# A change to a kernel

A Trainium2 kernel in raw Bass. Each change is traced through the code before it is run; then its result is given, and at the end why.

## The inputs

From the reference program:

~~~python
kernel_name = 'mk_decoder_postln_d1_seqx_r4_cb35d7'
~~~

The reference program's inputs, by name, type and shape:

~~~text
x: float32 [4, 1024, 256]
ctx_1024: float32 [4, 64, 256]
L0_attn_W_in: float32 [512, 256]
L0_attn_conv_w: float32 [256, 1, 5]
L0_attn_conv_b: float32 [256]
L0_attn_a_param: float32 [256]
L0_attn_W_out: float32 [256, 256]
L0_attn_ln_w: float32 [256]
L0_attn_ln_b: float32 [256]
L0_xattn_Wq: float32 [256, 256]
L0_xattn_Wk: float32 [256, 256]
L0_xattn_Wv: float32 [256, 256]
L0_xattn_gru_wih: float32 [768, 256]
L0_xattn_gru_whh: float32 [768, 256]
L0_xattn_gru_bih: float32 [768]
L0_xattn_gru_bhh: float32 [768]
L0_xattn_slot_norm_w: float32 [256]
L0_xattn_input_norm_w: float32 [256]
L0_ffn_gate_w: float32 [8, 256]
L0_ffn_expert_w: float32 [8, 256, 256]
~~~

## The kernel

This version passes the check below. Parts that the changes do not touch are left out, as marked.

~~~python
from contextlib import ExitStack
import concourse.bass as bass
from concourse import mybir
ALU = mybir.AluOpType
ACT = mybir.ActivationFunctionType
F32 = mybir.dt.float32
F32R = mybir.dt.float32r
I32 = mybir.dt.int32
AX_X = mybir.AxisListType.X
P = 128
BANK = 512
EPS_LN = 1e-5
EPS_RMS = 1e-6
EPS_ATTN = 1e-6
B = 4
ITERS = 3
RSQRT_SEED = 0x5F3759DF
PASSES = ((0, 0), (1, 0), (0, 1))
def decoder_layer(nc, x, xT, ctxT, vecs, w_inT, w_outT, wq, wkT, wvT, wihT, whhT, gateT, expertT,
                  lnw, lnb, ident_in, order_in, out, x1_dram):
    TOK, D = x.shape
    M = ctxT.shape[1] // B
    T = TOK // B
    C = D // P
    J = T // BANK
    TJ = BANK // P
    NT = T // P
    G3 = wihT.shape[1]
    E = gateT.shape[1]
# ... lines 30 to 34 left out
    U = J * C
    SCALE = float(D) ** -0.5
    ROW = D + 2
    REGION = P + TOK
    NS = E + 1
    CW = P + NS
    NTL = TOK // P + E - 1
    TG = 3
    NG = NTL // TG
# ... lines 44 to 50 left out
    rows = nc.dram_tensor("sorted_rows", (E * REGION + P, ROW), F32, kind="Internal").ap()
# ... lines 52 to 55 left out
    with root:
        def space(stack, side=None):
            def sb(name, shape, dt=F32):
                return stack.enter_context(nc.sbuf_tensor(name, shape, dt, side=side))
            return sb
        def sem(name):
            return root.enter_context(nc.semaphore(name))
        sb = space(root)
        psum = root.enter_context(nc.psum_tensor("psum", [P, 8, BANK], F32))
        slots = [sb("slots_hi", [P, C, B, T], F32R), sb("slots_lo", [P, C, B, T], F32R)]
        full = sb("slots_full", [P, C, B, T])
# ... lines 67 to 72 stand in the diff
        order = sb("order", [P, E])
        epsc = sb("epsc", [P, 3])
        consts_in, consts_set = sem("consts_in"), sem("consts_set")
        s_hi, s_lo, sq_done, ssum_done = sem("s_hi"), sem("s_lo"), sem("sq_done"), sem("ssum_done")
        def col(c, i):
            return vec[:, c, i:i + 1]
        def rsqrt_steps(eng, link, v, y, t, eps):
            link(eng.tensor_scalar(v, v, eps, None, ALU.add))
            link(eng.tensor_scalar(t.bitcast(I32), v.bitcast(I32), 1, None, ALU.logical_shift_right))
            link(eng.tensor_scalar(y.bitcast(I32), t.bitcast(I32), -1, RSQRT_SEED, ALU.mult, ALU.add))
            for _ in range(3):
# ... lines 84 to 94 left out
        w1_in = sem("w1_in")
        pad_set, pad_saved = sem("pad_set"), sem("pad_saved")
        pad = gru[:, 2 * B - 1, 0:ROW]
        x_in = [sem(f"x_in_{i}") for i in range(2)]
        xt_in = sem("xt_in")
        gate_mm, val_mm, gate_ev, val_ev = sem("gate_mm"), sem("val_mm"), sem("gate_ev"), sem("val_ev")
        tap_act, tap_pool, conv = sem("tap_act"), sem("tap_pool"), sem("conv")
        gated, scanned = sem("gated"), sem("scanned")
        out_mm, res_done, xb_done = sem("out_mm"), sem("res_done"), sem("xb_done")
        bn1, agg1, bn2, agg2, mul_done, add_done = (
            sem("bn1"), sem("agg1"), sem("bn2"), sem("agg2"), sem("mul_done"), sem("add_done"))
        ln_ln, ln_rs, ln_nm, n1_done, n2_done = (
            sem("ln_ln"), sem("ln_rs"), sem("ln_nm"), sem("n1_done"), sem("n2_done"))
        x1_saved, x1_T, x1_ev = sem("x1_saved"), sem("x1_T"), sem("x1_ev")
        ctx_in, w2_in, w4_in = sem("ctx_in"), sem("w2_in"), sem("w4_in")
        ctx_sq, ctx_ms, ctx_ln, ctx_rs, ctx_n = (
            sem("ctx_sq"), sem("ctx_ms"), sem("ctx_ln"), sem("ctx_rs"), sem("ctx_n"))
        k_mm, k_ev, v_mm, v_ev = sem("k_mm"), sem("k_ev"), sem("v_mm"), sem("v_ev")
        fold_mm, fold_ev, fold_hi, fold_lo = sem("fold_mm"), sem("fold_ev"), sem("fold_hi"), sem("fold_lo")
        vp_mm, vp_hi, vp_lo, wh_hi, wh_lo = sem("vp_mm"), sem("vp_hi"), sem("vp_lo"), sem("wh_hi"), sem("wh_lo")
        bias_set, fold_zero = sem("bias_set"), sem("fold_zero")
# ... lines 116 to 143 left out
        gat = sbg("gathered", [P, 4 * TG, ROW])
# ... lines 145 to 181 left out
        with nc.Block() as block:
            @block.sync
            def _(sp):
# ... lines 185 to 228 left out
            def _(act):
# ... lines 230 to 342 left out
            def _(pool):
# ... lines 344 to 398 left out
            def _(pe):
# ... lines 400 to 486 left out
            def _(dve):
# ... lines 488 to 561 left out
                def second(b):
                    for j in range(J):
# ... lines 564 to 567 left out
                        dve.wait_ge(n1_done, NT * b + TJ * (j + 1))
# ... lines 569 to 571 left out
                        dve.tensor_tensor(part, part, xt[:, tiles(j), :], ALU.add).then_inc(add_done, 1)
# ... lines 573 to 606 left out
        prep.close()
        p1.close()
        score_mm, topped, exped, inverted = sem("score_mm"), sem("topped"), sem("exped"), sem("inverted")
        stack_hi, stack_lo, d_mm, d_ln, d_rd = sem("stack_hi"), sem("stack_lo"), sem("d_mm"), sem("d_ln"), sem("d_rd")
        attn_done, at_hi, at_lo = sem("attn_done"), sem("at_hi"), sem("at_lo")
        r_mm, hn_mm, xn_mm, z_mm = sem("r_mm"), sem("hn_mm"), sem("xn_mm"), sem("z_mm")
        r_act, z_act, n_act, t_dve, t2_dve = sem("r_act"), sem("z_act"), sem("n_act"), sem("t_dve"), sem("t2_dve")
        d_pool, e_dve, s_dve = sem("d_pool"), sem("e_dve"), sem("s_dve")
        ss_hi, ss_lo, ss_mm, ss_ln, rstd_done = (
            sem("ss_hi"), sem("ss_lo"), sem("ss_mm"), sem("ss_ln"), sem("rstd_done"))
# ... lines 617 to 629 stand in the diff
            sem("var_done"), sem("ln_done"), sem("rs_done"), sem("nm_done"), sem("idx_done"), sem("out_ready"))
        out_saved = [sem(f"out_saved_{r}") for r in range(4)]
        late = ExitStack()
# ... lines 633 to 639 stand in the diff
        cum4 = [sbl(f"cum4_{i}", [P, E, TJ + 1]) for i in range(2)]
        late.close()
        tmp = ExitStack()
        sb4 = space(tmp)
# ... lines 644 to 654 left out
        ones_f = sb4("ones_f", [P, P])
# ... lines 656 to 660 left out
        reset8 = sb4("reset8", [P, E, NT + 1])
        reset4 = sb4("reset4", [P, E, TJ + 1])
# ... lines 663 to 668 left out
        PAIRS = ITERS * 2
        QU = 2 * U
        NB = 2 * J
# ... lines 672 to 688 stand in the diff
        def row_slot(n):
            return n % (3 * NT)
        def table(r, w):
# ... lines 692 to 698 left out
        t_base, t_off, t_dup = (gru[:, 7, i * NTL:(i + 1) * NTL].bitcast(I32) for i in range(1, 4))
# ... lines 700 to 711 left out
        def block_of(i):
            return i // J, blk(i % J)
# ... lines 714 to 716 left out
            return t[:].rearrange("p (j n) -> p j n", j=J)
        with nc.Block() as block:
            @block.sync
# ... lines 720 to 727 stand in the diff
                sp.wait_ge(ss_mm, NB * PAIRS)
                sp.wait_ge(ss_lo, NB * PAIRS)
                sp.wait_ge(ssum_done, NB * PAIRS)
                for i in range(NB + 2):
                    load_x1(i)
                sp.wait_ge(tile_mm, 2 * NT)
                sp.dma_start(ew, chunks(expertT)).then_inc(ew_in, 16)
# ... lines 735 to 748 stand in the diff
                def mean_squares(f, m):
                    n = NB * f + m
                    h, j = m // J, m % J
                    pe.wait_ge(ss_lo, n + 1)
                    if m == 0 and f > 0:
                        pe.wait_ge(d_ln, f)
                    for d in range(2):
                        last = pe.matmul(psum[:, S_B + j, :], mean_h[h][:], ssp[d][:, n % 2, :],
# ... lines 757 to 762 stand in the diff
                    for j in range(J):
                        todo = [(h, c, w, d) for h in range(2) for c in range(C) for w, d in PASSES]
                        for i, (h, c, w, d) in enumerate(todo):
# ... lines 766 to 769 left out
                def sums(f):
                    pe.wait_ge(stack_lo, f + 1)
                    for j in range(J):
                        for d in range(2):
                            last = pe.matmul(psum[:, S_B + j, :], ones_h[:], stack[d][:, blk(j)],
                                             start=d == 0, stop=d == 1)
# ... lines 776 to 782 stand in the diff
                def token_tile(n):
                    b, i = n // NT, n // TJ
# ... lines 785 to 804 stand in the diff
                        last = pe.matmul(psum[:, BANK_OF[n], c * CW:(c + 1) * CW], full[:, c, b, tok_cols],
                                         eyeg[:, c, :], start=True, stop=True)
                    last.then_inc(tile_mm, 1)
# ... lines 808 to 820 stand in the diff
                    h, j, c = place(q)
                    b, u = seq(k, h), QU * k + q
                    between = between or {}
                    def hidden(gate):
                        return [(wh[w][:, i, gate * D + c * P:gate * D + (c + 1) * P], slots[d][:, i, b, blk(j)])
                                for i in range(C) for w, d in PASSES]
                    def update(gate):
                        return [(vp[w][:, b, gate * D + c * P:gate * D + (c + 1) * P],
                                 at[(2 * k + h) % 3][:, blk(j)]) for w in range(2)]
                    def run(bank, pairs, start=True, stop=True):
                        for i, (w, d) in enumerate(pairs):
                            last = pe.matmul(psum[:, bank, :], w, d, start=start and i == 0,
                                             stop=stop and i == len(pairs) - 1)
                        return last
                    if u > 1:
                        pe.wait_ge(r_act, u - 1)
                    run(R_B + u % 2, hidden(0), stop=False)
                    if q % U == 0:
                        pe.wait_ge(at_lo, 2 * k + h + 1)
                    run(R_B + u % 2, update(0), start=False).then_inc(r_mm, 1)
                    if "R" in between:
                        between["R"]()
                    if u > 0:
                        pe.wait_ge(t_dve, u)
                    run(HN_B, hidden(2)).then_inc(hn_mm, 1)
                    if "HN" in between:
                        between["HN"]()
                    if u > 0:
                        pe.wait_ge(t2_dve, u)
                    run(XN_B, update(2)).then_inc(xn_mm, 1)
                    if "XN" in between:
                        between["XN"]()
                    if u > 1:
# ... lines 854 to 862 stand in the diff
                        last = pe.transpose(psum[:, i % 2, c * P:(c + 1) * P],
                                            gat[:, i % (4 * TG), c * P:(c + 1) * P], ident[:])
                    last.then_inc(turn_mm, 1)
                def expert(i):
# ... lines 867 to 869 left out
                    off = pe.value_load(t_off[0:1, i:i + 1], min_val=0, max_val=(E - 1) * D)
                    for c in range(C):
                        last = pe.matmul(psum[:, 2 + i % 6, 0:D], wT[:, i % TG, c, :], ew[:, c, bass.ds(off, D)],
# ... lines 873 to 878 left out
                for m in range(NB):
                    mean_squares(0, m)
                scores(0)
                sums(0)
                mean_squares(1, 0)
                mean_squares(1, 1)
                def first_squares(f):
                    mean_squares(f, 0)
                    mean_squares(f, 1)
# ... lines 888 to 921 stand in the diff
                turn(1)
                for i in range(NTL):
                    expert(i)
# ... lines 925 to 927 left out
            def _(act):
# ... lines 929 to 934 left out
                def rms(f):
# ... lines 936 to 939 left out
                    act.activation(pair_banks(inv), psum[:, S_B:S_B + J, :], ACT.Ln,
                                   bias=epsc[:, 0:1]).then_inc(ss_ln, 1)
                    act.wait_ge(ss_ln, f + 1)
# ... lines 943 to 947 left out
                def normaliser(f):
                    act.wait_ge(d_mm, f + 1)
                    act.preload_act_table_set("natural_log_exp_and_others")
                    act.activation(pair_banks(inv), psum[:, S_B:S_B + J, :], ACT.Ln,
                                   bias=epsc[:, 1:2]).then_inc(d_ln, 1)
                    act.wait_ge(d_ln, f + 1)
                    act.activation(inv[:], inv[:], ACT.Exp, scale=-1.0).then_inc(d_rd, 1)
                def r_gate(k, q):
                    c, u = q % C, QU * k + q
                    act.wait_ge(r_mm, u + 1)
                    if u > 2:
                        act.wait_ge(s_dve, u - 2)
                    act.activation(X(u), psum[:, R_B + u % 2, :], ACT.Sigmoid,
                                   bias=brz[:, c, 0:1]).then_inc(r_act, 1)
# ... lines 962 to 965 left out
                def z_gate(k, q):
                    c, u = q % C, QU * k + q
                    act.wait_ge(z_mm, u + 1)
                    if u > 2:
                        act.wait_ge(s_dve, u - 2)
                    act.activation(Z(u), psum[:, Z_B + u % 2, :], ACT.Sigmoid,
                                   bias=brz[:, c, 1:2]).then_inc(z_act, 1)
                def squares(k, m):
                    h, j = m // J, m % J
                    act.wait_ge(s_dve, QU * k + C * (m + 1))
                    act.wait_ge(ssum_done, NB * (k + 2) + m)
                    act.activation(sqb[:], full[:, :, seq(k, h), blk(j)], ACT.Square).then_inc(sq_done, 1)
                def row(n):
                    act.wait_ge(score_ev, n + 1)
                    if n >= 3 * NT:
                        act.wait_ge(row_out[0], 16 * NT)
                    wide = psum[:, BANK_OF[n], 0:C * CW].rearrange("p (c w) -> p c w", c=C)[:, :, 0:P]
                    act.activation(rowb[:, row_slot(n), 0:D].rearrange("p (c w) -> p c w", c=C), wide, ACT.Identity,
                                   bias=scs[:, n, E:E + 1]).then_inc(row_ev, 1)
                def row_square(n):
                    act.wait_ge(row_ev, n + 1)
                    if n > 0:
                        act.wait_ge(sq_ev, n)
                    act.activation(junk[:], rowb[:, row_slot(n), 0:D], ACT.Square,
                                   accum_out=ssq[:, n:n + 1]).then_inc(sq_ev, 1)
# ... lines 991 to 1020 left out
                for k in range(LAST):
                    later, prev = k + 2 < PAIRS, k > 0
# ... lines 1023 to 1050 left out
                    if later:
# ... lines 1052 to 1057 left out
                    z_gate(k, 6)
                    if later:
                        squares(k, 2)
# ... lines 1061 to 1077 stand in the diff
                        row_square(second)
                    if third is not None:
                        row(third)
                    z_gate(LAST, q)
                    if third is not None:
                        row_square(third)
                    if fourth is not None:
                        row(fourth)
                        row_square(fourth)
# ... lines 1087 to 1103 left out
            def _(pool):
                def difference(k, q):
                    h, j, c = place(q)
                    u = QU * k + q
                    pool.wait_ge(n_act, u + 1)
                    if u > 1:
                        pool.wait_ge(e_dve, u - 1)
                    pool.tensor_tensor(DF(u), full[:, c, seq(k, h), blk(j)], X(u), ALU.subtract).then_inc(d_pool, 1)
                def add_squares(k, m):
# ... lines 1113 to 1116 left out
                    pool.tensor_tensor(square_sum(f, m), sqb[:, 0, :], sqb[:, 1, :], ALU.add).then_inc(ssum_done, 1)
# ... lines 1118 to 1125 left out
                def add_x1(i):
                    b, cols = block_of(i)
                    pool.wait_ge(x1_in3[i % 2], 16 * (i // 2 + 1))
                    pool.wait_ge(s_dve, UL - QU + C * (i + 1))
                    pool.tensor_tensor(full[:, :, b, cols], full[:, :, b, cols], x1b[:, i % 2],
                                       ALU.add).then_inc(w_add, 1)
                def send_row(n, g):
                    pool.wait_ge(dest_set, g + 1)
                    pool.wait_ge(side_set, 2 * (g + 1))
                    pool.wait_ge(row_ev, n + 1)
                    pool.indirect_dma_start(rows[:], bass.IndirectOffsetOnAxis(dest[:, n:n + 1], 0),
                                            rowb[:, row_slot(n), :], None, bounds_check=E * REGION - 1,
                                            oob_is_err=False).then_inc(row_out[g], 16)
# ... lines 1139 to 1154 left out
                pool.memset(ones_f[:], 1.0).then_inc(rc_set, 1)
                pool.memset(reset8[:], 1.0).then_inc(rc_set, 1)
                pool.memset(reset4[:], 1.0).then_inc(rc_set, 1)
                pool.wait_ge(rc_set, 9)
                pool.tensor_scalar(tri[:], tri[:], 0.0, None, ALU.is_ge).then_inc(rc_set, 1)
                pool.memset(reset8[:, :, 0:1], 0.0).then_inc(rc_set, 1)
                pool.memset(reset4[:, :, 0:1], 0.0).then_inc(rc_set, 1)
# ... lines 1162 to 1164 left out
                for k in range(LAST):
                    later, prev = k + 2 < PAIRS, 0 < k
# ... lines 1167 to 1170 left out
                    difference(k, 1)
                    if prev:
                        low(k - 1, 3, 1)
                    for m in range(3):
                        difference(k, 2 * m + 2)
                        if later:
                            add_squares(k, m)
                            low(k, m, 0)
                        difference(k, 2 * m + 3)
                        if later:
# ... lines 1181 to 1211 stand in the diff
                    pool.wait_ge(out_saved[r], 16 * TG * len(range(r, NG, 4)))
            @block.vector
            def _(dve):
# ... lines 1215 to 1236 left out
                def attention(f):
# ... lines 1238 to 1241 left out
                    for h in range(2):
# ... lines 1243 to 1249 left out
                        dve.tensor_tensor(a[other, :], sc[mine, :], a[mine, :].bitcast(F32),
                                          ALU.subtract).then_inc(at_lo, 1)
                def hidden_part(k, q):
                    c, u = q % C, QU * k + q
                    dve.wait_ge(r_act, u + 1)
                    dve.wait_ge(hn_mm, u + 1)
                    dve.scalar_tensor_tensor(out=X(u), in0=psum[:, HN_B, :], scalar=col(c, V_BHH + 2), in1=X(u),
                                             op0=ALU.add, op1=ALU.mult).then_inc(t_dve, 1)
                def input_part(k, q):
                    u = QU * k + q
                    dve.wait_ge(t_dve, u + 1)
                    dve.wait_ge(xn_mm, u + 1)
                    dve.tensor_tensor(X(u), psum[:, XN_B, :], X(u), ALU.add).then_inc(t2_dve, 1)
                def candidate(k, q):
                    hidden_part(k, q)
                    input_part(k, q)
                def mix(k, q):
# ... lines 1267 to 1272 left out
                    dve.tensor_tensor(full[:, c, seq(k, h), blk(j)], X(u), Z(u), ALU.add).then_inc(s_dve, 1)
                def high(k, m):
                    h, j = m // J, m % J
                    dve.wait_ge(s_dve, QU * k + C * (m + 1))
                    dve.tensor_copy(slots[0][:, :, seq(k, h), blk(j)],
                                    full[:, :, seq(k, h), blk(j)]).then_inc(s_hi, 1)
                def settle(k, q):
                    mix(k, q)
                    if q % C == C - 1 and k + 2 < PAIRS:
                        high(k, q // C)
                def gate_centre():
                    dve.wait_ge(g_mean, 1)
                    gm = psum[:, S_B, 0:E].rearrange("p (a n) -> p a n", a=1).broadcast_to([P, C, E])
                    dve.tensor_tensor(eyeg[:, :, P:P + E], eyeg[:, :, P:P + E], gm, ALU.subtract).then_inc(g_set, 1)
                def score(n):
                    dve.wait_ge(tile_mm, n + 1)
                    halves = psum[:, BANK_OF[n], 0:C * CW].rearrange("p (c w) -> p w c", c=C)[:, P:CW, :]
                    dve.reduce_sum(scs[:, n, :], halves, AX_X).then_inc(score_ev, 1)
                def choose(g):
                    t0, n = GROUPS[g]
                    link = Chain(dve, route, 7 * g)
                    points, r, v = scs[:, t0:t0 + n, 0:E], rt[:, 0:n, :], mx[:, 0, 0:n]
                    h1, c1 = hot(g), cum(g)
                    def each(a):
                        return a.rearrange("p (t n) -> p t n", n=1).broadcast_to([P, n, E])
                    ranked = order[:].rearrange("p (t n) -> p t n", t=1).broadcast_to([P, n, E])
                    dve.wait_ge(score_ev, t0 + n)
                    link(dve.reduce_max(v, points, AX_X))
                    link(dve.tensor_tensor(r, points, each(v), ALU.is_ge))
                    link(dve.tensor_tensor(r, r, ranked, ALU.mult))
                    link(dve.reduce_max(v, r, AX_X))
                    link(dve.tensor_tensor(h1[:, :, 1:1 + n].rearrange("p e t -> p t e"), r, each(v), ALU.is_equal))
                    if g == 0:
                        dve.wait_ge(rc_set, 14)
# ... lines 1307 to 1313 stand in the diff
                    t0, n = GROUPS[g]
                    v = rt[:].rearrange("p t e -> p (t e)")[:, 0:E * n].rearrange("p (e t) -> p e t", e=E)
                    dve.wait_ge(rank_mm, g + 1)
                    dve.tensor_tensor(v, rank_rows(g), hot(g)[:, :, 1:1 + n], ALU.mult).then_inc(dest_step, 1)
                    dve.wait_ge(dest_step, 2 * g + 1)
                    dve.reduce_sum(mx[:, 1, 0:n], v.rearrange("p e t -> p t e"), AX_X).then_inc(dest_step, 1)
                    dve.wait_ge(dest_step, 2 * g + 2)
                    dve.tensor_copy(dest[:, t0:t0 + n], mx[:, 1, 0:n]).then_inc(dest_set, 1)
# ... lines 1322 to 1333 stand in the diff
                    dve.wait_ge(s_dve, UL + QU - C + c + 1)
                    dve.tensor_tensor(full[:, c, b, cols], full[:, c, b, cols], x1b[:, 1, c, :],
                                      ALU.add).then_inc(w_last, 1)
                def add_ident(c):
                    dve.wait_ge(ew_in, 16)
                    part = ew[:, c].rearrange("p (e d) -> p e d", d=D)[:, :, c * P:(c + 1) * P]
                    eye = ident[:].rearrange("p (a n) -> p a n", a=1).broadcast_to([P, E, P])
                    dve.scalar_tensor_tensor(out=part, in0=eye, scalar=2.0, in1=part, op0=ALU.mult,
                                             op1=ALU.add).then_inc(ew_id, 1)
                def tile_table():
# ... lines 1344 to 1349 left out
                    dve.wait_ge(cnt_mm, 1)
# ... lines 1351 to 1369 left out
                    dve.tensor_scalar(t_base, t_first, float(P), None, ALU.add).then_inc(base_set, 1)
# ... lines 1371 to 1381 left out
                def variance(g):
                    dve.wait_ge(agg, TG * (g + 1))
                    dve.tensor_tensor(mv3[:, g % 2, :, 1], mv3[:, g % 2, :, 1], ring_part(g, D),
                                      ALU.add).then_inc(var_done, 1)
                def out_index(g):
                    if g >= 4:
                        dve.wait_ge(out_saved[g % 4], 16 * TG * (g // 4))
                    dve.tensor_tensor(oidx[:, g % 4, :], ring_part(g, D + 1).bitcast(I32),
                                      t_dup[:, TG * g:TG * (g + 1)], ALU.add).then_inc(idx_done, 1)
# ... lines 1391 to 1405 left out
                for k in range(LAST):
                    later, prev = k + 2 < PAIRS, k > 0
                    candidate(k, 0)
                    if k > 0:
                        settle(k - 1, QU - 1)
                    candidate(k, 1)
                    settle(k, 0)
                    if prev:
# ... lines 1414 to 1419 stand in the diff
                    if later:
                        ss_low(k + 2, 0)
                    candidate(k, 4)
                    weights(k + 1)
                    settle(k, 3)
                    candidate(k, 5)
                    settle(k, 4)
                    if later:
                        ss_low(k + 2, 1)
# ... lines 1429 to 1512 stand in the diff
                        statistics(i)
                    variance(g)
                    out_index(g)
                    offset(g)
        tmp.close()
        p2.close()
_NAMES = ['x', 'xT', 'ctxT', 'vecs', 'w_inT', 'w_outT', 'wq', 'wkT', 'wvT', 'wihT', 'whhT', 'gateT', 'expertT',
          'lnw', 'lnb', 'ident', 'order']
def kernel(x, ctx_1024, L0_attn_W_in, L0_attn_conv_w, L0_attn_conv_b, L0_attn_a_param, L0_attn_W_out, L0_attn_ln_w,
# ... lines 1522 to 1530 left out
    rows = x_.reshape(-1, d)
# ... lines 1532 to 1560 left out
~~~

## The check

Each version is built for the chip and then run in the instruction-level simulator with its race detector on. The run must end, and the outputs must be finite and agree with the reference within bounds. A version can fail by a data race, a semaphore race, a deadlock, NaN or inf, wrong values, a read of memory that it has not written, or a refusal by the build. The simulator fills memory that was never written with NaN and refuses most reads of bytes that still belong to an earlier tile. The race detector takes semaphore waits and drains, with what follows from them, as order. Queue order serves between TensorE's matmuls and transposes, except in the row-tile case below; on another engine it does not order a compute instruction's write after an earlier compute instruction's read, whatever the distance. It also counts as data races, when nothing orders them, two engines on one PSUM bank and 32-partition quadrant, reads included; two matmuls from different row tiles of one tiling mode into one bank and quadrant; and two Pool instructions in which different Q7 cores both read or both write the same 16 partitions, the cores being counted from each operand's start partition. A wait on an engine's compute instruction covers its earlier compute instructions. Most reads of SBUF or PSUM bytes last written under another tensor's name are refused, padding included.

## Change 1, to the kernel above

~~~diff
--- before.py
+++ after.py
@@ -67,6 +67,9 @@
         gru = sb("gru", [P, 2 * B, BANK])
         vec = sb("vec", [P, C, NV])
         ident = sb("ident", [P, P])
+        over_means = ExitStack()
+        scs = space(over_means)("token_scores", [P, B * NT, NS])
+        over_means.close()
         mean_h = [sb(f"mean_half{h}", [P, P], F32R) for h in range(2)]
         ones_h = sb("ones_halves", [P, P], F32R)
         mean_f = sb("mean_f", [P, P])
@@ -617,13 +620,14 @@
         rc_set, gw_in, eye_set, g_mean, g_set = (
             sem("rc_set"), sem("gw_in"), sem("eye_set"), sem("g_mean"), sem("g_set"))
         x1_in3 = [sem(f"x1_in3_{r}") for r in range(2)]
-        w_add, w_last, ew_in, ew_id = sem("w_add"), sem("w_last"), sem("ew_in"), sem("ew_id")
+        w_add, w_mid, w_last, ew_in, ew_id = sem("w_add"), sem("w_mid"), sem("w_last"), sem("ew_in"), sem("ew_id")
         tile_mm, score_ev, row_ev, sq_ev = sem("tile_mm"), sem("score_ev"), sem("row_ev"), sem("sq_ev")
         route, rank_mm, dest_step, dest_set, side_set = (
             sem("route"), sem("rank_mm"), sem("dest_step"), sem("dest_set"), sem("side_set"))
-        row_out = [sem(f"row_out_{g}") for g in range(5)]
+        row_out = [sem(f"row_out_{g}") for g in range(6)]
         cnt_mm, tab, base_set, more_set = sem("cnt_mm"), sem("tab"), sem("base_set"), sem("more_set")
         gat_in = [sem(f"gat_in_{r}") for r in range(4)]
+        gat_first = [sem(f"gat_first_{i}") for i in range(3)]
         turn_mm, turn_ev, y_mm, bn_done, agg = (
             sem("turn_mm"), sem("turn_ev"), sem("y_mm"), sem("bn_done"), sem("agg"))
         var_done, ln_done, rs_done, nm_done, idx_done, out_ready = (
@@ -633,7 +637,6 @@
         sbl = space(late)
         rowb = sbl("row_block", [P, 3 * NT, ROW])
         x1b = sbl("x1_block", [P, 2, C, BANK])
-        scs = sbl("token_scores", [P, B * NT, NS])
         hot8 = [sbl(f"hot8_{i}", [P, E, NT + 1]) for i in range(2)]
         cum8 = [sbl(f"cum8_{i}", [P, E, NT + 1]) for i in range(2)]
         hot4 = [sbl(f"hot4_{i}", [P, E, TJ + 1]) for i in range(2)]
@@ -672,17 +675,19 @@
         LAST = PAIRS - 1
         UL = QU * LAST
         ew = full[:, :, 0:2, :].rearrange("p c b t -> p c (b t)")
-        GROUPS = ((0, NT), (NT, NT), (2 * NT, NT), (3 * NT, TJ), (3 * NT + TJ, TJ))
+        GROUPS = ((0, NT), (NT, NT), (2 * NT, TJ), (2 * NT + TJ, TJ), (3 * NT, TJ), (3 * NT + TJ, TJ))
         NGRP = len(GROUPS)
-        BANK_OF = (6, 7, 6, 7, 6, 7, 6, 7, 6, 7, 6, 6, 7, 6, 7, 6, 7, 6, 6, 7, 6, 7, 6, 7, 7, 0, 1, 2, 5, 7, 0, 1)
-        BEFORE = (None, None, 0, 1, 2, 3, 4, 5, 6, 7, 8, 10, None, 11, 12, 13, 14, 15, 17, None, 18, 19, 20, 21, 23,
-                  None, None, None, None, 24, 25, 26)
-        RANK_B = (7, 7, 6, 4, 6)
+        BANK_OF = (6, 7, 6, 7, 6, 7, 6, 7, 7, 6, 7, 6, 7, 6, 7, 6, 6, 7, 6, 7, 7, 6, 7, 6, 6, 7, 6, 7, 0, 1, 2, 5)
+        BEFORE = (None, None, 0, 1, 2, 3, 4, 5, 7, None, 8, 9, 10, 11, 12, 13, 15, None, 16, 17, 19, None, 20, 21,
+                  23, None, 24, 25, None, None, None, None)
+        DEST_BEFORE = {9: 1, 17: 3, 21: 5, 25: 7}
+        RANK_B = (6, 7, 6, 7, 4, 6)
+        RANK_BEFORE = (7, 15, 19, 23, None, 27)
         CNT_B = 3
         def hot(g):
-            return hot8[g % 2] if g < 3 else hot4[g % 2]
+            return hot8[g] if g < 2 else hot4[g % 2]
         def cum(g):
-            return cum8[g % 2] if g < 3 else cum4[g % 2]
+            return cum8[g] if g < 2 else cum4[g % 2]
         def rank_rows(g):
             n = GROUPS[g][1]
             return psum[:, RANK_B[g], 0:E * n].rearrange("p (e t) -> p e t", e=E)
@@ -720,8 +725,10 @@
             def _(sp):
                 def load_x1(i):
                     b, cols = block_of(i)
-                    if i >= 2:
+                    if 2 <= i < 5:
                         sp.wait_ge(w_add, i - 1)
+                    if i >= 5:
+                        sp.wait_ge(w_mid, i - 4)
                     sp.dma_start(x1b[:, i % 2], x1_f[:, :, b, cols]).then_inc(x1_in3[i % 2], 16)
                 sp.wait_ge(rc_set, 9)
                 sp.dma_start(eyeg[:, :, P:P + E], chunks(gateT)).then_inc(gw_in, 16)
@@ -735,14 +742,19 @@
                 for i in range(NB + 2, 2 * NB):
                     load_x1(i)
                 sp.wait_ge(base_set, 1)
+                def row_of(i):
+                    return sp.value_load(t_base[0:1, i:i + 1], min_val=0, max_val=E * REGION)
+                first_rows = [row_of(i) for i in range(TG)]
                 for g, (_, n) in enumerate(GROUPS):
                     sp.wait_ge(row_out[g], 16 * n)
-                for g in range(NG):
+                for i in range(TG):
+                    sp.dma_start(gat[:, i, :], rows[bass.ds(first_rows[i], P), :]).then_inc(gat_first[i], 16)
+                for g in range(1, NG):
                     if g >= 4:
                         sp.wait_ge(turn_mm, TG * (g - 3))
                         sp.wait_ge(idx_done, g - 3)
                     for i in range(TG * g, TG * (g + 1)):
-                        at_row = sp.value_load(t_base[0:1, i:i + 1], min_val=0, max_val=E * REGION)
+                        at_row = row_of(i)
                         sp.dma_start(gat[:, i % (4 * TG), :], rows[bass.ds(at_row, P), :]).then_inc(gat_in[g % 4], 16)
             @block.tensor
             def _(pe):
@@ -757,6 +769,8 @@
                                          start=h == 0 and d == 0, stop=h == 1 and d == 1)
                     last.then_inc(ss_mm, 1)
                 def scores(f):
+                    if f == 1:
+                        pe.wait_ge(g_set, 1)
                     pe.wait_ge(s_hi, NB * f + NB)
                     pe.wait_ge(s_lo, NB * f + NB)
                     pe.wait_ge(ss_ln, f + 1)
@@ -776,7 +790,7 @@
                     last.then_inc(d_mm, 1)
                 def gate_mean():
                     pe.wait_ge(gw_in, 16)
-                    pe.wait_ge(d_ln, PAIRS)
+                    pe.wait_ge(ss_ln, 2)
                     for c in range(C):
                         last = pe.matmul(psum[:, S_B, 0:E], mean_f[:], eyeg[:, c, P:P + E], start=c == 0, stop=c == C - 1)
                     last.then_inc(g_mean, 1)
@@ -785,20 +799,24 @@
                     if n == 0:
                         pe.wait_ge(g_set, 1)
                         pe.wait_ge(eye_set, C)
-                    if i < 2 * B - 1:
+                    if i < 3:
                         pe.wait_ge(w_add, i + 1)
+                    elif i < 2 * B - 1:
+                        pe.wait_ge(w_mid, i - 2)
                     else:
                         pe.wait_ge(w_last, C)
                     if BEFORE[n] is not None:
                         pe.wait_ge(score_ev, BEFORE[n] + 1)
                         pe.wait_ge(row_ev, BEFORE[n] + 1)
-                    if n in (12, 19):
-                        pe.wait_ge(dest_step, 1 if n == 12 else 3)
-                    if n in (25, 26):
-                        pe.wait_ge(r_act, UL + QU - 26 + n)
-                    if n == 27:
+                    if n in DEST_BEFORE:
+                        pe.wait_ge(dest_step, DEST_BEFORE[n])
+                    if n < 2:
+                        pe.wait_ge(d_ln, PAIRS)
+                    if n in (28, 29):
+                        pe.wait_ge(r_act, UL + QU - 29 + n)
+                    if n == 30:
                         pe.wait_ge(z_act, UL + QU - 1)
-                    if n == 28:
+                    if n == 31:
                         pe.wait_ge(t2_dve, UL + QU)
                     tok_cols = slice((n % NT) * P, (n % NT + 1) * P)
                     for c in range(C):
@@ -808,13 +826,11 @@
                 def ranks(g):
                     n = GROUPS[g][1]
                     pe.wait_ge(route, 7 * (g + 1))
-                    if g < 3:
-                        pe.wait_ge(score_ev, (10, 17, 23)[g])
-                        pe.wait_ge(row_ev, (10, 17, 23)[g])
-                    if g == 3:
+                    if g == 4:
                         pe.wait_ge(t_dve, UL + QU)
-                    if g == 4:
-                        pe.wait_ge(dest_step, 5)
+                    else:
+                        pe.wait_ge(score_ev, RANK_BEFORE[g])
+                        pe.wait_ge(row_ev, RANK_BEFORE[g])
                     pe.matmul(rank_rows(g), tri[:], hot(g)[:, :, 1:1 + n], start=True, stop=False)
                     pe.matmul(rank_rows(g), ones_f[:], cum(g)[:, :, 0:n], start=False, stop=True).then_inc(rank_mm, 1)
                 def unit(k, q, between=None):
@@ -854,9 +870,11 @@
                         pe.wait_ge(z_act, u - 1)
                     run(Z_B + u % 2, hidden(1) + update(1)).then_inc(z_mm, 1)
                 def turn(i):
-                    if i % TG == 0:
-                        g = i // TG
-                        pe.wait_ge(gat_in[g % 4], 16 * TG * (g // 4 + 1))
+                    g = i // TG
+                    if g == 0:
+                        pe.wait_ge(gat_first[i], 16)
+                    elif i % TG == 0:
+                        pe.wait_ge(gat_in[g % 4], 16 * TG * (g // 4 + (g % 4 > 0)))
                     if i > 1:
                         pe.wait_ge(turn_ev, i - 1)
                     for c in range(C):
@@ -888,34 +906,39 @@
                 for k in range(LAST):
                     unit(k, 0)
                     unit(k, 1, {"XN": lambda: mean_squares(k + 1, 2)})
-                    unit(k, 2, {"R": lambda: mean_squares(k + 1, 3)})
+                    unit(k, 2, {"R": lambda: mean_squares(k + 1, 3), "XN": lambda: None if k else gate_mean()})
                     scores(k + 1)
                     unit(k, 3)
                     unit(k, 4)
                     unit(k, 5, {"XN": lambda: sums(k + 1)})
                     unit(k, 6)
-                    unit(k, 7, {"R": (lambda: first_squares(k + 2)) if k + 2 < PAIRS else gate_mean})
-                unit(LAST, 0, {"R": lambda: token_tile(0), "HN": lambda: token_tile(1), "XN": lambda: token_tile(2)})
+                    if k + 2 < PAIRS:
+                        unit(k, 7, {"R": lambda: first_squares(k + 2)})
+                def tile(n):
+                    return lambda: token_tile(n)
+                unit(LAST - 1, 7, {"R": tile(0), "HN": tile(1), "XN": tile(2)})
                 token_tile(3)
-                unit(LAST, 1, {"R": lambda: token_tile(4), "HN": lambda: token_tile(5), "XN": lambda: token_tile(6)})
+                unit(LAST, 0, {"R": tile(4), "HN": tile(5), "XN": tile(6)})
                 token_tile(7)
-                unit(LAST, 2, {"R": lambda: token_tile(8), "HN": lambda: token_tile(9), "XN": lambda: token_tile(10)})
-                ranks(0)
-                unit(LAST, 3, {"R": lambda: token_tile(11), "HN": lambda: token_tile(12), "XN": lambda: token_tile(13)})
+                unit(LAST, 1, {"HN": lambda: ranks(0), "XN": tile(8)})
+                token_tile(9)
+                token_tile(10)
+                unit(LAST, 2, {"R": tile(11), "HN": tile(12), "XN": tile(13)})
                 token_tile(14)
-                unit(LAST, 4, {"R": lambda: token_tile(15), "HN": lambda: token_tile(16), "XN": lambda: token_tile(17)})
-                ranks(1)
-                unit(LAST, 5, {"R": lambda: token_tile(18), "HN": lambda: token_tile(19)})
-                token_tile(20)
-                unit(LAST, 6, {"R": lambda: token_tile(21), "HN": lambda: token_tile(22), "XN": lambda: token_tile(23)})
-                unit(LAST, 7, {"HN": lambda: ranks(2), "XN": lambda: token_tile(24)})
-                for n in range(25, 4 * NT):
+                token_tile(15)
+                unit(LAST, 3, {"HN": lambda: ranks(1), "XN": tile(16)})
+                token_tile(17)
+                unit(LAST, 4, {"R": tile(18), "HN": tile(19)})
+                unit(LAST, 5, {"R": lambda: ranks(2), "HN": tile(20), "XN": tile(21)})
+                token_tile(22)
+                unit(LAST, 6, {"R": tile(23)})
+                unit(LAST, 7, {"R": lambda: ranks(3), "HN": tile(24), "XN": tile(25)})
+                for n in range(26, 4 * NT):
                     token_tile(n)
-                    if n == 27:
-                        ranks(3)
                 ranks(4)
+                ranks(5)
                 pe.wait_ge(z_act, UL + QU)
-                pe.matmul(psum[:, CNT_B, 0:E], ones_f[:], cum(4)[:, :, TJ], start=True, stop=True).then_inc(cnt_mm, 1)
+                pe.matmul(psum[:, CNT_B, 0:E], ones_f[:], cum(5)[:, :, TJ], start=True, stop=True).then_inc(cnt_mm, 1)
                 pe.wait_ge(more_set, 1)
                 pe.wait_ge(ew_id, C)
                 turn(0)
@@ -1061,17 +1084,26 @@
                     r_gate(k, 7)
                     if later:
                         ss_high(k + 2, 2)
+                    else:
+                        act.wait_ge(d_mm, PAIRS)
+                        act.wait_ge(at_lo, 2 * PAIRS)
+                        row(0)
+                        row_square(0)
                     n_gate(k, 7)
+                    if not later:
+                        row(1)
                     z_gate(k, 7)
-                act.wait_ge(d_mm, PAIRS)
-                act.wait_ge(at_lo, 2 * PAIRS)
+                row_square(1)
+                row(2)
+                row_square(2)
                 for q, (first, second, third, fourth) in enumerate((
-                        (0, 1, 2, 3), (4, 5, 6, 7), (8, 9, 10, None), (11, 12, 13, 14), (15, 16, 17, None),
-                        (18, 19, None, 20), (21, 22, 23, None), (None, None, 24, None))):
+                        (3, 4, 5, 6), (7, None, 8, None), (9, 10, 11, 12), (13, 14, 15, 16),
+                        (17, 18, None, 19), (None, None, None, 20), (21, 22, 23, None), (None, None, None, 24))):
                     r_gate(LAST, q)
                     if first is not None:
                         row(first)
-                        row(second)
+                        if second is not None:
+                            row(second)
                         row_square(first)
                     n_gate(LAST, q)
                     if second is not None:
@@ -1181,31 +1213,14 @@
                             low(k, m, 1)
                         else:
                             add_x1(m)
+                group_of = [g for g, (_, n) in enumerate(GROUPS) for _ in range(n)]
                 difference(LAST, 0)
-                add_x1(3)
-                difference(LAST, 1)
-                difference(LAST, 2)
-                add_x1(4)
-                difference(LAST, 3)
-                for n in range(0, 3):
-                    send_row(n, 0)
-                difference(LAST, 4)
-                add_x1(5)
-                send_row(3, 0)
-                send_row(4, 0)
-                difference(LAST, 5)
-                for n in range(5, 8):
-                    send_row(n, 0)
-                difference(LAST, 6)
-                add_x1(6)
-                send_row(8, 1)
-                send_row(9, 1)
-                difference(LAST, 7)
-                for n in range(10, 16):
-                    send_row(n, 1)
-                for g in range(2, NGRP):
-                    for n in range(GROUPS[g][0], GROUPS[g][0] + GROUPS[g][1]):
-                        send_row(n, g)
+                sent = 0
+                for q, n in ((1, 1), (2, 4), (3, 4), (4, 4), (5, 4), (6, 4), (7, 11)):
+                    difference(LAST, q)
+                    for i in range(sent, sent + n):
+                        send_row(i, group_of[i])
+                    sent = sent + n
                 for i in range(NTL):
                     send_out(i)
                 for r in range(4):
@@ -1307,7 +1322,7 @@
                         link(dve.tensor_scalar(h1[:, :, 0], region[:], 1.0 / P, None, ALU.mult))
                     else:
                         link(dve.tensor_copy(h1[:, :, 0], cum(g - 1)[:, :, GROUPS[g - 1][1]]))
-                    flat = [a.rearrange("p e t -> p (e t)") for a in (c1[:], (reset8 if g < 3 else reset4)[:], h1[:])]
+                    flat = [a.rearrange("p e t -> p (e t)") for a in (c1[:], (reset8 if g < 2 else reset4)[:], h1[:])]
                     link(dve.tensor_tensor_scan(out=flat[0], data0=flat[1], data1=flat[2], initial=0.0,
                                                 op0=ALU.mult, op1=ALU.add))
                 def destinations(g):
@@ -1322,12 +1337,18 @@
                 def side(g):
                     t0, n = GROUPS[g]
                     s0 = row_slot(t0)
-                    if g >= 3:
+                    if g >= 4:
                         dve.wait_ge(row_out[0], 16 * NT)
                     dve.tensor_copy(rowb[:, s0:s0 + n, D + 1].bitcast(I32), tok[:, t0:t0 + n]).then_inc(side_set, 1)
                     dve.wait_ge(sq_ev, t0 + n)
                     dve.tensor_scalar(rowb[:, s0:s0 + n, D], ssq[:, t0:t0 + n], EPS_LN / D, EPS_LN * EPS_LN,
                                       ALU.mult, ALU.add).then_inc(side_set, 1)
+                def add_x1(i):
+                    b, cols = block_of(i)
+                    dve.wait_ge(x1_in3[i % 2], 16 * (i // 2 + 1))
+                    dve.wait_ge(s_dve, UL - QU + C * (i + 1))
+                    dve.tensor_tensor(full[:, :, b, cols], full[:, :, b, cols], x1b[:, i % 2],
+                                      ALU.add).then_inc(w_mid, 1)
                 def add_last(c):
                     b, cols = block_of(2 * B - 1)
                     dve.wait_ge(x1_in3[1], 64)
@@ -1414,6 +1435,8 @@
                         ss_low(k + 1, 3)
                     candidate(k, 2)
                     settle(k, 1)
+                    if k == 0:
+                        gate_centre()
                     tops(k + 1)
                     candidate(k, 3)
                     settle(k, 2)
@@ -1429,84 +1452,94 @@
                     candidate(k, 6)
                     settle(k, 5)
                     attention(k + 1)
-                    candidate(k, 7)
-                    settle(k, 6)
                     if later:
+                        candidate(k, 7)
+                        settle(k, 6)
                         ss_low(k + 2, 2)
-                gate_centre()
+                hidden_part(LAST - 1, 7)
                 score(0)
+                input_part(LAST - 1, 7)
+                score(1)
+                settle(LAST - 1, 6)
+                score(2)
                 hidden_part(LAST, 0)
-                score(1)
-                input_part(LAST, 0)
-                settle(LAST - 1, QU - 1)
-                score(2)
                 score(3)
                 score(4)
-                hidden_part(LAST, 1)
+                input_part(LAST, 0)
+                settle(LAST - 1, 7)
+                add_x1(3)
                 score(5)
-                input_part(LAST, 1)
-                settle(LAST, 0)
                 score(6)
                 score(7)
                 choose(0)
+                hidden_part(LAST, 1)
+                side(0)
+                destinations(0)
+                input_part(LAST, 1)
+                settle(LAST, 0)
                 score(8)
+                score(9)
                 hidden_part(LAST, 2)
-                score(9)
+                score(10)
+                score(11)
                 input_part(LAST, 2)
                 settle(LAST, 1)
-                score(10)
-                side(0)
-                destinations(0)
-                score(11)
-                hidden_part(LAST, 3)
+                add_x1(4)
                 score(12)
-                input_part(LAST, 3)
-                settle(LAST, 2)
                 score(13)
                 score(14)
                 score(15)
+                choose(1)
+                hidden_part(LAST, 3)
+                destinations(1)
+                input_part(LAST, 3)
+                settle(LAST, 2)
+                side(1)
+                score(16)
+                score(17)
                 hidden_part(LAST, 4)
-                score(16)
+                score(18)
                 input_part(LAST, 4)
-                choose(1)
                 settle(LAST, 3)
-                score(17)
-                side(1)
-                destinations(1)
-                score(18)
+                add_x1(5)
+                score(19)
+                choose(2)
                 hidden_part(LAST, 5)
-                score(19)
+                destinations(2)
                 input_part(LAST, 5)
                 settle(LAST, 4)
+                side(2)
                 score(20)
                 score(21)
+                score(22)
                 hidden_part(LAST, 6)
-                score(22)
+                score(23)
                 input_part(LAST, 6)
                 settle(LAST, 5)
-                score(23)
-                add_ident(0)
-                choose(2)
+                add_x1(6)
+                choose(3)
                 hidden_part(LAST, 7)
+                side(3)
+                destinations(3)
                 input_part(LAST, 7)
                 settle(LAST, 6)
-                side(2)
-                destinations(2)
                 add_last(0)
                 score(24)
+                score(25)
                 settle(LAST, 7)
                 add_last(1)
-                for n in range(25, 28):
-                    score(n)
-                choose(3)
+                score(26)
+                score(27)
+                choose(4)
                 for n in range(28, 32):
                     score(n)
-                choose(4)
-                side(3)
-                destinations(3)
+                choose(5)
                 side(4)
                 destinations(4)
+                side(5)
+                destinations(5)
                 tile_table()
+                add_ident(0)
                 add_ident(1)
                 for g in range(NG):
                     for i in range(TG * g, TG * (g + 1)):
~~~

### Trace

**Step 1. Hunks in order.**
- `scs` moves onto the addresses of `mean_h`, `ones_h` and leaves the `late` stack.
- New semaphores `w_mid`, `gat_first[0..2]`; `row_out` grows to 6.
- `GROUPS` becomes 6 entries; `BANK_OF`, `BEFORE`, `RANK_B` change; `DEST_BEFORE`, `RANK_BEFORE` appear.
- SP: `load_x1` waits on `w_mid` from i=5; the first three gathers get own semaphores.
- PE: `gate_mean` moves to k=0, unit 2; `scores(1)` waits `g_set`; tiles start in unit (LAST-1,7).
- ACT: rows 0..2 around unit (LAST-1,7), then a new table of four rows per unit.
- Pool: adds 3..6 leave; sends are regrouped.
- DVE: `add_x1(3..6)` arrive; scores, chooses and sides are reordered.

**Step 2. Constants.** `ew` views 2·T columns per c as E·D. The bank waits and loops fit C=2, J=2, NT=8, TJ=4, E=8, PAIRS=6, QU=8, LAST=5, UL=40. NTL=39, NG=13.

**Step 3. `scs` overlay.** It holds 32·9·4 = 1152 bytes: both `mean_h` (1024) and 128 bytes of `ones_h`. Could a score overwrite a weight still in use? The last printed reads are `mean_squares(5,3)` and `sums(5)`, in units (4,2) and (4,5). `score(n)` starts with `dve.wait_ge(tile_mm, n + 1)`, and tile 0 follows those matmuls on PE, so the wait covers them. `mean_f` begins past the overlay. Scores are written before `row` and `choose` read them.

**Step 4. `late` shift.** `hot8` and the rest move down 1152 bytes. The temporaries beneath are in omitted lines, so nothing is concluded there.

**Step 5. `gate_mean` early.** It writes bank `S_B` after `pe.wait_ge(ss_ln, 2)`, so the second `Ln` has read the bank. `scores(1)` waits `g_set`, which holds back later writes to `S_B` until the DVE read. PE now stalls for `ss_ln` before the z run of unit (0,2). Whether ACT issues `rms(1)` before `z_gate(0,2)` is in lines 1023 to 1050, which are left out.

**Step 6. x1 adds.** Loads 2,3,4 wait `w_add` 1,2,3; loads 5,6,7 wait `w_mid` 1,2,3, i.e. adds 3,4,5. Each frees the right slot of two. Tiles 12..15 need `w_mid` 1, 16..19 need 2, 20..23 need 3, 24..27 need 4, matching adds 3,4,5,6. `ew` overwrites sequences 0 and 1 only after `tile_mm` 16. The DVE adds have SBUF operands of equal shape.

**Step 7. Bank reuse.** Bank 6 order: t0,2,4,6, ranks0, t9,11,13,15,16,18, ranks2, t21,23,24,26, ranks5. Bank 7 order: t1,3,5,7,8,10,12,14, ranks1, t17,19,20,22, ranks3, t25,27. Sample checks: t8 waits 8 scores and rows; t9 waits `dest_step` 1; ranks1 waits 15; t25 waits `dest_step` 7; ranks5 waits 27. Tiles 28..31 use 0,1,2,5 behind the `r_act`, `z_act` and `t2_dve` waits. Every reuse names its previous reader.

**Step 8. Progress of unit (4,7).** t0 is issued after the r run, `score(0)` follows `hidden_part`, and ACT's `row(0)` follows `r_gate(4,7)`. t1 and the xn run need no row; t2 needs row 0. `input_part` then lets `n_gate` run. t3 needs row 1, issued before `z_gate(4,7)`. This moves forward.

**Step 9. Units (5,0) and (5,1).** ACT q=0 has (3,4,5,6). t5 needs `row_ev` 4, and `row(3)` precedes `n_gate`. t7 after the unit needs `row_ev` 6, and `row(5)` is third, before `z_gate(5,0)`. q=1 has (7,None,8,None): `side(0)` needs `sq_ev` 8, met by `row_square(7)` before `n_gate`. t10, after the unit, needs row 8, again in q=1.

**Step 10. Unit (5,2) and what follows.** PE runs `unit(LAST, 2, {"R": tile(11), "HN": tile(12), "XN": tile(13)})`, then `token_tile(14)`, then `token_tile(15)`, then `unit(LAST, 3, ...)`. ACT q=2 has (9,10,11,12). t11 needs `row_ev` 10 (row 9, after `r_gate(5,2)`, whose r run is issued before t11). t12 needs row 10, t13 row 11, t14 `row_ev` 13, which `row(12)` gives after `z_gate(5,2)`.

What does t15 need? `BEFORE[15]` is 13, so PE executes `pe.wait_ge(row_ev, 14)`, meaning `row(13)`. The ACT table puts 13 first in q=3: (13,14,15,16). The loop body is `r_gate(LAST, q)` and only then `row(first)`. `r_gate(LAST, 3)` has u=43 and does `act.wait_ge(r_mm, u + 1)`, that is 44.

**Step 11. Who can raise `r_mm` to 44?** Each `unit` raises it once, by `run(R_B + u % 2, update(0), start=False).then_inc(r_mm, 1)`. Units up to (5,2) give 43. The 44th comes from `unit(LAST, 3)`, issued after `token_tile(15)` on PE. Could the wait let later PE work pass? It stands in PE's program before that work; TensorE's reorder window, per the Trainium skill's tensor engine page, only pulls weight loads ahead while matmuls start in program order. Could rows be counted elsewhere? `row_ev` is raised by `row`, and rows 0..12 have been issued exactly once before q=3, giving 13. So PE waits for `row(13)` on ACT, and ACT waits for `r_mm` 44 on PE.

The old code had no such cycle: there t14 followed unit 3 and needed row 12, second in q=3.

**Step 12. Remaining places.** t22 needs row 20, fourth in q=5, issued before `r_gate(5,6)`; that closes. `gat_in[0]` first serves g=4, and the expression g//4 + (g%4>0) gives 1; g=1 gives 1, g=5 gives 2. Pool sends total 1+4·5+11 = 32.

**Step 13. Weighing.** The cycle in step 11 involves two in-order engines and fixed numbers, so it occurs on every schedule. The doubt of step 5, `rms(1)` against unit (0,2), would be a hang too. No race or wrong read was found ahead of it in the printed lines. The forecast is a deadlock at token tile 15, with PE waiting on `row_ev` 14 and ACT on `r_mm` 44.

Verdict before the run: it deadlocks (chance of passing: 4 in 100).

### Result

The version deadlocked.

~~~text
DeadlockException: Deadlock detected!
simulate(): machine quiescent with 48 timeline(s) still parked — deadlock:
  core 0 I-1265: parked on SemWait { wait: SyncWait { sync_type: semaphore, id: 202, ant_name: Some("tile_mm"), wait_mode: sem_ge_imm, wait_value: Some(16), wait_reg: None }, receive_overhead_ns: 0 }
  core 0 I-3412: parked on SemWait { wait: SyncWait { sync_type: semaphore, id: 204, ant_name: Some("row_ev"), wait_mode: sem_ge_imm, wait_value: Some(14), wait_reg: None }, receive_overhead_ns: 29 }
~~~

## Trying a fix

Steps 10 and 11 found this fault. The parked `row_ev` 14 is the wait of `token_tile(15)` on PE, for `row(13)`. The parked `tile_mm` 16 waits for that tile. Tile 15 must follow the r run of `unit(LAST, 3)`, which frees `r_gate(LAST, 3)` and `row(13)`.

~~~diff
--- before.py
+++ after.py
@@ -926,6 +926,5 @@
                 unit(LAST, 2, {"R": tile(11), "HN": tile(12), "XN": tile(13)})
                 token_tile(14)
-                token_tile(15)
-                unit(LAST, 3, {"HN": lambda: ranks(1), "XN": tile(16)})
+                unit(LAST, 3, {"R": tile(15), "HN": lambda: ranks(1), "XN": tile(16)})
                 token_tile(17)
                 unit(LAST, 4, {"R": tile(18), "HN": tile(19)})
~~~

The r run now raises `r_mm` to 44 first, so ACT can issue `row(13)` and tile 15 can start. `choose(1)` then gets score 15, and `ranks(1)` still follows both the tile and the hn run. Tile 16 needs `row(15)`, issued after `n_gate(LAST, 3)`. Later units, Pool sends and bank reuse close by the printed counts. The risk is a race or a space fault hidden behind the deadlock, in left-out lines. Chance of passing: 84 in 100.

The patched version passed the check.

The run confirms the repair in the simulator; it was not run on a chip. The patch cures the fault: PE now issues the r run of `unit(LAST, 3)` before tile 15, and no wait is removed or loosened. It gives up only the early place of that tile, ahead of unit 3. The count the forecast gave for `r_mm` and its order of later tiles fit the pass, which also showed no hidden race or space fault.

## Why change 1 failed

The rule comes from the code: a tile that needs a row from ACT's entry for unit q must stand behind the r run of that unit on PE, because the ACT loop issues `r_gate(LAST, q)` before `row(first)`.

Before the change, tile 14 needed row 12, second in the q=3 entry, and stood behind unit 3, so this order held.

A chip would hang too (not run). The Trainium skill's page on debugging hangs names unsatisfiable semaphore waits as a cause.

The trace in hindsight. The forecast was right, and steps 10 and 11 decided it; the deadlock and the pass after tile 15 moved bear them out.

Steps 4 and 5 left doubts resting on omitted lines: the tensors beneath the shifted `late` block, and `rms(1)` against unit (0,2). The patched version keeps both changes and passes, so neither fails this check. The trace named no second fault, and none showed.

To carry over. When tiles are moved between recurrent units on PE and their row evacuations are regrouped on ACT, list every wait that ACT meets before it issues the row that a tile waits for, and check that the matmuls which those waits need, directly or through another engine, stand before that tile on PE. Tile 15 now stands after the r run that `row(13)` needs. A row that ACT issues after a later gate of the unit also needs that gate's runs ahead of the tile.
